# Reordered prologue of the conditioned transformer block: setup loads, modulation sections, weight splits, first projections and first scores interleaved across the engines

A Trainium2 kernel in raw Bass, reviewed for correctness before it was run.

## The reference

~~~python
import numpy as np
import jax
import jax.numpy as jnp
def _softmax(x, axis=-1):
    return jax.nn.softmax(x, axis=axis)
def _gelu(x):
    return jax.nn.gelu(x, approximate=True)
def _silu(x):
    return jax.nn.silu(x)
def _sigmoid(x):
    return jax.nn.sigmoid(x)
def _layernorm(x, axis=-1, eps=1e-05):
    m = jnp.mean(x, axis=axis, keepdims=True)
    v = jnp.var(x, axis=axis, keepdims=True)
    return (x - m) / jnp.sqrt(v + eps)
def _scatter_add(tgt, idx, src, axis=0):
    return tgt.at[idx].add(src)
def _segment_sum(src, seg, n):
    return jax.ops.segment_sum(src, seg, n)
kernel_name = 'mk_cond_seq_d1_seqx_r2_440f1b'
def setup_inputs(seed: int=0):
    np.random.seed(seed)
    _w = jnp.asarray
    def _rec_inputs():
        import jax
        import jax.numpy as jnp
        _rk = jax.random.key(seed)
        x = 1.648e-05 + 1 * jax.random.normal(jax.random.fold_in(_rk, 1), (8, 512, 576), jnp.float32)
        _lenS = 512 - jax.random.randint(jax.random.fold_in(_rk, 7), (8,), 0, max(1, 512 // 4) + 1, jnp.int32)
        _lenS2 = 512 - jax.random.randint(jax.random.fold_in(_rk, 8), (8,), 0, max(1, 512 // 4) + 1, jnp.int32)
        cond_1152 = 0.00914911 + 1.00357 * jax.random.normal(jax.random.fold_in(_rk, 11), (8, 576), jnp.float32)
        return (x, cond_1152)
    x, cond_1152 = _rec_inputs()
    def _L0_cond_setup():
        import math
        import jax, jax.numpy as jnp
        import numpy as np
        B, T, D = (8, 512, 576)
        H = 16
        E = 4
        EPS = 1e-06
        def _layer_norm(x):
            mu = jnp.mean(x, axis=-1, keepdims=True)
            var = jnp.mean(jnp.square(x - mu), axis=-1, keepdims=True)
            return (x - mu) * jax.lax.rsqrt(var + EPS)
        def _modulate(x, shift, scale):
            return x * (1.0 + scale) + shift
        def _attention(y, qkv_w, qkv_b, out_w, out_b):
            b, t, d = y.shape
            hd = d // H
            qkv = y @ qkv_w + qkv_b
            q, k, v = jnp.split(qkv, 3, axis=-1)
            q = q.reshape(b, t, H, hd).transpose(0, 2, 1, 3)
            k = k.reshape(b, t, H, hd).transpose(0, 2, 1, 3)
            v = v.reshape(b, t, H, hd).transpose(0, 2, 1, 3)
            scores = jnp.einsum('bhqd,bhkd->bhqk', q, k) / math.sqrt(hd)
            attn = jax.nn.softmax(scores, axis=-1)
            out = jnp.einsum('bhqk,bhkd->bhqd', attn, v)
            out = out.transpose(0, 2, 1, 3).reshape(b, t, d)
            return out @ out_w + out_b
        key = jax.random.key(seed)
        ks = jax.random.split(key, 12)
        std = 0.02
        return {'x': jax.random.normal(ks[0], (B, T, D), dtype=jnp.float32), 'c': jax.random.normal(ks[1], (B, D), dtype=jnp.float32), 'qkv_w': jax.random.normal(ks[2], (D, 3 * D), dtype=jnp.float32) * std, 'qkv_b': jnp.zeros((3 * D,), dtype=jnp.float32), 'out_w': jax.random.normal(ks[3], (D, D), dtype=jnp.float32) * std, 'out_b': jnp.zeros((D,), dtype=jnp.float32), 'w1': jax.random.normal(ks[4], (D, E * D), dtype=jnp.float32) * std, 'b1': jnp.zeros((E * D,), dtype=jnp.float32), 'w2': jax.random.normal(ks[5], (E * D, D), dtype=jnp.float32) * std, 'b2': jnp.zeros((D,), dtype=jnp.float32), 'ada_w': jax.random.normal(ks[6], (D, 6 * D), dtype=jnp.float32) * std, 'ada_b': jnp.zeros((6 * D,), dtype=jnp.float32)}
    _L0_cond_all = _L0_cond_setup()
    _L0_cond_in = {k: v for k, v in _L0_cond_all.items() if k in ('qkv_w', 'qkv_b', 'out_w', 'out_b', 'w1', 'b1', 'w2', 'b2', 'ada_w', 'ada_b')}
    del _L0_cond_all
    return {'x': x, 'cond_1152': cond_1152, 'L0_cond_qkv_w': _L0_cond_in['qkv_w'], 'L0_cond_qkv_b': _L0_cond_in['qkv_b'], 'L0_cond_out_w': _L0_cond_in['out_w'], 'L0_cond_out_b': _L0_cond_in['out_b'], 'L0_cond_w1': _L0_cond_in['w1'], 'L0_cond_b1': _L0_cond_in['b1'], 'L0_cond_w2': _L0_cond_in['w2'], 'L0_cond_b2': _L0_cond_in['b2'], 'L0_cond_ada_w': _L0_cond_in['ada_w'], 'L0_cond_ada_b': _L0_cond_in['ada_b']}
def reference(x, cond_1152, L0_cond_qkv_w, L0_cond_qkv_b, L0_cond_out_w, L0_cond_out_b, L0_cond_w1, L0_cond_b1, L0_cond_w2, L0_cond_b2, L0_cond_ada_w, L0_cond_ada_b):
    import jax
    import jax.numpy as jnp
    def _L0_cond_ref(x, c, qkv_w, qkv_b, out_w, out_b, w1, b1, w2, b2, ada_w, ada_b):
        import math
        import jax, jax.numpy as jnp
        import numpy as np
        B, T, D = (8, 512, 576)
        H = 16
        E = 4
        EPS = 1e-06
        def _layer_norm(x):
            mu = jnp.mean(x, axis=-1, keepdims=True)
            var = jnp.mean(jnp.square(x - mu), axis=-1, keepdims=True)
            return (x - mu) * jax.lax.rsqrt(var + EPS)
        def _modulate(x, shift, scale):
            return x * (1.0 + scale) + shift
        def _attention(y, qkv_w, qkv_b, out_w, out_b):
            b, t, d = y.shape
            hd = d // H
            qkv = y @ qkv_w + qkv_b
            q, k, v = jnp.split(qkv, 3, axis=-1)
            q = q.reshape(b, t, H, hd).transpose(0, 2, 1, 3)
            k = k.reshape(b, t, H, hd).transpose(0, 2, 1, 3)
            v = v.reshape(b, t, H, hd).transpose(0, 2, 1, 3)
            scores = jnp.einsum('bhqd,bhkd->bhqk', q, k) / math.sqrt(hd)
            attn = jax.nn.softmax(scores, axis=-1)
            out = jnp.einsum('bhqk,bhkd->bhqd', attn, v)
            out = out.transpose(0, 2, 1, 3).reshape(b, t, d)
            return out @ out_w + out_b
        mods = (jax.nn.silu(c) @ ada_w + ada_b)[:, None, :]
        m0, m1, m2, m3, m4, m5 = jnp.split(mods, 6, axis=-1)
        y = _modulate(_layer_norm(x), m0, m1)
        x = x + m2 * _attention(y, qkv_w, qkv_b, out_w, out_b)
        y = _modulate(_layer_norm(x), m3, m4)
        y = jax.nn.gelu(y @ w1 + b1, approximate=True)
        x = x + m5 * (y @ w2 + b2)
        return x
    x = _L0_cond_ref(x, cond_1152, L0_cond_qkv_w, L0_cond_qkv_b, L0_cond_out_w, L0_cond_out_b, L0_cond_w1, L0_cond_b1, L0_cond_w2, L0_cond_b2, L0_cond_ada_w, L0_cond_ada_b)
    return x
_drawn_inputs = setup_inputs
def setup_inputs(seed=0):
    import zlib
    import numpy as np
    out = dict(_drawn_inputs(seed))
    spreads = {'L0_cond_qkv_b': (0.0, 0.574),
     'L0_cond_out_b': (0.0, 0.1),
     'L0_cond_b1': (0.0, 0.452),
     'L0_cond_b2': (0.0, 0.286),
     'L0_cond_ada_b': (0.0, 0.1)}
    factors = {}
    for name, (base, spread) in spreads.items():
        noise = np.random.default_rng([zlib.crc32(name.encode()), seed]).standard_normal(out[name].shape)
        drawn = base * np.exp(spread * noise) if base else spread * noise
        out[name] = jnp.asarray(drawn.astype(out[name].dtype))
    for name, factor in factors.items():
        out[name] = (out[name] * factor).astype(out[name].dtype)
    return out
~~~

## The kernel before

This version passed the check below.

Parts that the change does not touch are left out, as marked.

~~~python
import concourse.bass as bass
from concourse import mybir
F32 = mybir.dt.float32
F32R = mybir.dt.float32r
ACT = mybir.ActivationFunctionType
ALU = mybir.AluOpType
AX_X = mybir.AxisListType.X
B, T, D = 8, 512, 576
H, HD = 16, 36
E = 4 * D
P = 128
EPS = 1e-6
NT = T // P
NK = 5
TAIL = D - 4 * P
DP = NK * P
NQ = 4
HQ = H // NQ
NC = 2 * D // P
QW = HQ * HD
UN = 2 * H
VW = 2 * HD + 1
MW = HD + 2
HALF = D // 2
NJ = E // P
YA = 256
YB = D - YA
T_BANK = (1, 0, 1, 0, 0)
SCALE = float(HD) ** -0.5
RAW = E
CHUNKS = {0: (0, 1, 2), 1: (3, 4), 2: (5, 6), 3: (7, 8)}
# ... lines 32 to 54 left out
def unit_jobs(has_next):
    jobs = {unit: [] for unit in range(UN)}
    jobs[1], jobs[2], jobs[4] = [("P", NC - 1)], [("V", 1, 2)], [("V", 1, 3)]
    if has_next:
        for k, unit in enumerate((8, 8, 9, 10, 11)):
            jobs[unit].append(("T", k))
    for q in range(NQ if has_next else NQ - 1):
        jobs[8 * q + 6].append(("M", (q + 1) % NQ))
    if has_next:
        for c, unit in enumerate((13, 15, 18, 21, 24, 27, 30)):
            jobs[unit].append(("P", c))
        for t, unit in enumerate((19, 22, 25, 28)):
            jobs[unit].append(("V", 0, t))
    jobs["flush"] = [("P", 7), ("V", 1, 0), ("V", 1, 1)] if has_next else []
    for t in range(NT):
        jobs["flush"] += [("Y", t, 0), ("Y", t, 1)]
    return jobs
def in_order(jobs):
    return [j for k in list(range(UN)) + ["flush"] for j in jobs[k]]
PROLOGUE = ([("T", k) for k in range(NK)] + [("P", c) for c in range(NC - 1)]
            + [("V", 0, t) for t in range(NT)] + [("V", 1, 0), ("V", 1, 1), ("M", 0)])
JOBS = {True: unit_jobs(True), False: unit_jobs(False)}
N_BODY = len(in_order(JOBS[True]))
assert N_BODY % 2 == 0
SCORE_TILES = {0: (0, 1), 1: (2, 3, 4), 2: (5, 6, 7), 3: (8, 9, 10), 4: (11, 12, 13), 5: (14, 15)}
N_SCORE = HQ * NT
PIECE_UNITS = (7, 15, 22, 25, 28)
PIECE_CHUNKS = (1, 5, 9, 13)
class Uses:
    def __init__(self, first, jobs, b=0):
        self.first, self.jobs, self.b = first, jobs, b
    def full(self, job):
        return self.first + self.jobs.index(job) + 1
# ... lines 88 to 92 left out
def body_uses(b, has_next):
    return Uses(b * N_BODY + len(PROLOGUE), in_order(JOBS[has_next]), b)
def conditioned_block(nc, x, cond_t, wqk, bqk, wv, bv, wo, bo, w1, b1, w2, b2, ada_w, ada_b, out):
    base = (nc.sbuf_base + 63) // 64 * 64
    lay = Layout(nc, base)
    sem = nc.alloc_semaphore
    mods = nc.dram_tensor("mods", [6, B, D], F32, kind="Internal").ap()
    qk_scr = nc.dram_tensor("qk_scr", [B, 2, 2 * D, T], F32, kind="Internal").ap()
    x1 = nc.dram_tensor("x1", [B, T, D], F32, kind="Internal").ap()
    bias_o = nc.dram_tensor("bias_o", [D], F32, kind="Internal").ap()
    ident = lay.tile("ident", [P, P])
    stats = lay.tile("stats", [P, NT, 2, 6])
    moments = lay.tile("moments", [P, NT, 2])
    rstd = lay.tile("rstd", [P, NT])
    eps_half = lay.tile("eps_half", [P, 2, NT])
    modt = lay.tile("modt", [P, 2, NK])
    b1_sb = lay.tile("b1_sb", [P, NJ])
    small_at = lay.at
    nident = lay.tile("nident", [P, P])
    merge_f = lay.tile("merge_f", [VW, MW])
    merge = lay.tile("merge", [VW, MW], F32R)
    bqk_sb = lay.tile("bqk_sb", [P, NC])
    rowmax = lay.tile("rowmax", [P, NT, H])
    rden = lay.tile("rden", [P, 4, NT, 1])
    negmax = lay.tile("negmax", [HQ, 2, T], F32R)
    small_end = weights_at = lay.at
    wqk_hi = lay.tile("wqk_hi", [P, NK, 2 * D], F32R)
    wqk_lo = lay.tile("wqk_lo", [P, NK - 1, 2 * D], F32R)
    wv_hi = lay.tile("wv_hi", [P, NK, D], F32R)
    wv_lo = lay.tile("wv_lo", [P, NK - 1, D], F32R)
    y_hi = lay.tile("y_hi", [P, NK, T], F32R)
    y_lo = lay.tile("y_lo", [P, NK, T], F32R)
    y_tmp = lay.tile("y_tmp", [P, 2, T])
    dense = lay.tile("dense", [P, 2, 2, T], F32R)
    v_at = lay.at
    v_sb = lay.tile("v_sb", [P, NT, H, VW], F32R)
    v_end = lay.at
    wo_hi = lay.tile("wo_hi", [P, NK, D], F32R)
    wo_lo = lay.tile("wo_lo", [P, NK - 1, D], F32R)
    attn = lay.tile("attn", [P, NT, DP])
    xt = lay.tile("xt", [P, NT, DP])
    resid_tmp = lay.tile("resid_tmp", [P, D])
    c2_sb = lay.tile("c2_sb", [P, D])
    m2_sb = lay.tile("m2_sb", [P, D])
    pv_hi = lay.tile("pv_hi", [VW, 2, T], F32R)
    pv_at = lay.at
    pv_lo = lay.tile("pv_lo", [VW, 2, T], F32R)
    stacks_at = lay.at
    lay.at = pv_at
    pv_f = lay.tile("pv_f", [VW, 2, T])
    qs, ks = [], []
    for i in range(2):
        qs.append(lay.tile(f"qs{i}", [3 * HD + 2, HQ, T], F32R))
        ks.append(lay.tile(f"ks{i}", [3 * HD + 2, HQ, T], F32R))
    e_at = lay.at
    e_lo = lay.tile("e_lo", [P, 2, 2 * T], F32R)
    e_hi = lay.tile("e_hi", [P, 2, 2 * T], F32R)
    a_end = lay.at
    lay.at = e_at
    e_f = lay.tile("e_f", [P, 2, 2 * T])
    lay.at = e_at
    at_hi = lay.tile("at_hi", [P, 2, NK, P], F32R)
    at_lo = lay.tile("at_lo", [P, 2, NK, P], F32R)
    at_end = lay.at
    lay.at = stacks_at
    raw = [lay.tile(f"raw{i}", [P, NK, D]) for i in range(4)]
    cond_sb = lay.tile("cond_sb", [P, NK, B])
    cond_e = lay.tile("cond_e", [P, NK, B])
    cond_s = lay.tile("cond_s", [P, NK, B])
    bv_sb = lay.tile("bv_sb", [P, NK])
    bo_row = lay.tile("bo_row", [1, D])
    assert lay.at <= a_end <= nc.sbuf_usable_end, (lay.at, a_end)
    lay.at = v_at
    mod_row = lay.tile("mod_row", [B, 2, D])
    adab_sb = lay.tile("adab_sb", [B, 6, D])
    assert lay.at <= v_end
    lay.at = weights_at
    w1_hi = lay.tile("w1_hi", [P, NK, E], F32R)
    w1_lo = lay.tile("w1_lo", [P, NK - 1, E], F32R)
    raw_at = lay.at
    raw_b = lay.tile("raw_b", [P, RAW])
    c5_sb = lay.tile("c5_sb", [P, D])
    assert lay.at <= v_at
    lay.at = raw_at
    xr = lay.tile("xr", [P, NT, D])
    lay.at = v_at
    w2_pieces = [lay.tile(f"w2_piece{m}", [P, 4, 2, D], F32R) for m in range(NJ // 4)]
    assert w2_pieces and lay.at <= stacks_at
    lay.at = stacks_at
    xn = lay.tile("xn", [P, NT, DP])
    assert lay.at <= stacks_at + (e_at - stacks_at) // 2
    z_hi = lay.tile("z_hi", [P, NK, T], F32R)
    z_lo = lay.tile("z_lo", [P, NK, T], F32R)
    assert lay.at <= e_at
    h_hi = lay.tile("h_hi", [P, 2, T], F32R)
    h_lo = lay.tile("h_lo", [P, 2, T], F32R)
    w2_last = [lay.tile(f"w2_last{i}", [P, D], F32R) for i in range(2)]
    assert lay.at >= at_end
    g_f = lay.tile("g_f", [P, 2, T])
    w2_last.append(lay.tile("w2_last2", [P, D], F32R))
    assert lay.at <= nc.sbuf_usable_end
    lay.at = small_at
    m5_sb = lay.tile("m5_sb", [P, D])
    w2_last.append(lay.tile("w2_last3", [P, D], F32R))
# ... lines 197 to 201 left out
    mm = [nc.alloc_psum_tensor(f"mm{i}", [P, 512], F32) for i in range(2)]
    pv = [nc.alloc_psum_tensor(f"pv{i}", [P, 512], F32) for i in range(2)]
    sct = nc.alloc_psum_tensor("sct", [P, 2, 512], F32)
    scs = nc.alloc_psum_tensor("scs", [P, 2, 512], F32)
    y_pair = pv
    y_own = [sct[:, 0, :], sct[:, 1, :], scs[:, 0, :], scs[:, 1, :]]
    def at_psum(t, part):
        return scs[:, t % 2, :] if part == 0 else pv[t % 2][:, 0:P]
    s_const = sem("s_const")
    s_small = sem("s_small")
    s_ada = [sem(f"s_ada{i}") for i in range(2)]
    s_rawk = [sem(f"s_rawk{i}") for i in range(4)]
    s_cond = sem("s_cond")
    s_mod_full = sem("s_mod_full")
    s_mod_row = sem("s_mod_row")
    s_mod_out = [sem(f"s_mod_out{i}") for i in range(2)]
    s_bo_full = sem("s_bo_full")
    s_bo_done = sem("s_bo_done")
    s_bo_out = sem("s_bo_out")
    s_w_hi = sem("s_w_hi")
    s_w_lo = sem("s_w_lo")
    mm_full = sem("mm_full")
    xn_in = sem("xn_in")
    xr_in = sem("xr_in")
    modt_in = sem("modt_in")
# ... lines 227 to 265 left out
    sems_b = {n: sem("b_" + n) for n in (
        "raw w_hi w_lo mm_full xn_in xr_in modt_in m5_in chain var_done rstd_done c5_done"
        " scaled xhat_done ztmp_done zhi_done z_done g_done hhi_done h_done m2_done yo_done"
        " o_add out").split()}
    def gather_mod(eng, section, b, done):
        src = mods[section:section + 2, b, :]
        for n in range(2):
# ... lines 273 to 275 left out
        eng.dma_start(modt[TAIL:P, :, 4:5], tail).then_inc(done, 16)
    def load_rows(eng, dst, src, done):
        eng.dma_start(dst[:, 0:4, :], src[0:4 * P, :].rearrange("(k p) n -> p k n", p=P)).then_inc(done, 16)
        eng.dma_start(dst[0:TAIL, 4, :], src[4 * P:D, :]).then_inc(done, 16)
        eng.dma_start(dst[TAIL:P, 4, :], src[4 * P:D, :]).then_inc(done, 16)
    slow = nc.allow_non_contiguous_dma(reason="a feature to a partition, 5 KB a batch")
    slow.__enter__()
# ... lines 283 to 285 left out
    def _(sp):
        def write_chunk(b, c):
            sp.wait_ge(p_done, b * NC + c + 1)
            sp.dma_start(qk_scr[b, :, c * P:(c + 1) * P, :].rearrange("h p t -> p h t"),
                         f32(dense[:, c % 2, :, :])).then_inc(dense_out[c % 2], 16)
        def load_stack(b, q, half, units=None):
# ... lines 292 to 299 left out
            for dst, first, parts in ((qs[par], 0, (0, 1, 0)), (ks[par], QW, (0, 0, 1))):
                at = 2 * QW * q + first + 2 * half * HD
                for n, part in enumerate(parts):
                    sp.dma_start(f32(dst[n * HD:(n + 1) * HD, heads, :]),
                                 qk_scr[b, part, at:at + 2 * HD, :].rearrange("(i r) t -> r i t", r=HD)
                                 ).then_inc(stack_in[par][half], 16)
        def load_neg(count, q):
            sp.wait_ge(neg_done, count)
            for n in range(2):
                sp.dma_start(f32(qs[q % 2][3 * HD + n:3 * HD + n + 1, :, :]), f32(negmax[:, n, :])
                             ).then_inc(rows_in[q % 2], 16)
        def load_x(b, done):
            for t in range(NT):
                sp.dma_start(xt[:, t, 0:D], x[b, t * P:(t + 1) * P, :]).then_inc(done, 16)
        def load_piece(n):
            if n > 0:
# ... lines 316 to 328 left out
        def load_x1(b):
            for t in range(NT):
                sp.dma_start(xn[:, t, 0:D], x1[b, t * P:(t + 1) * P, :]).then_inc(sems_b["xn_in"], 16)
            gather_mod(sp, 3, b, sems_b["modt_in"])
        for s in dense_out:
            sp.sem_inc(s, 16)
        sp.sem_inc(x1_out, 16)
        load_rows(sp, cond_sb, cond_t, s_small)
        for s in range(6):
            sp.dma_start(adab_sb[:, s, :], ada_b[s * D:(s + 1) * D].partition_broadcast(B)).then_inc(s_small, 16)
        sp.dma_start(bqk_sb[:, :], bqk).then_inc(s_small, 16)
        sp.dma_start(b1_sb[:, :], b1).then_inc(s_small, 16)
        sp.dma_start(bv_sb[:, 0:4], bv[0:4 * P].rearrange("(k p) -> p k", p=P)).then_inc(s_small, 16)
        sp.dma_start(bv_sb[0:TAIL, 4:5], bv[4 * P:D].rearrange("(p o) -> p o", o=1)).then_inc(s_small, 16)
        sp.dma_start(bo_row[:, :], bo.rearrange("(o n) -> o n", o=1)).then_inc(s_small, 16)
        load_rows(sp, raw[0], ada_w[:, 0:D], s_ada[0])
        load_rows(sp, raw[1], ada_w[:, D:2 * D], s_ada[1])
        load_x(0, xn_in)
        for i in range(2):
            load_rows(sp, raw[2 + i], wqk[:, i * D:(i + 1) * D], s_rawk[i])
        for s in range(6):
            sp.wait_ge(s_mod_row, 2 * s + 2)
            sp.dma_start(mods[s], mod_row[:, s % 2, :]).then_inc(s_mod_out[s % 2], 16)
            if s + 2 < 6:
                load_rows(sp, raw[s % 2], ada_w[:, (s + 2) * D:(s + 3) * D], s_ada[s % 2])
            if s == 1:
                for i in range(2):
                    sp.wait_ge(s_mod_out[i], 16)
                gather_mod(sp, 0, 0, modt_in)
        for i, w in enumerate((wv, wo)):
            sp.wait_ge(s_w_hi, i + 1)
            sp.wait_ge(s_w_lo, 2 * i + 2)
            load_rows(sp, raw[2 + i], w, s_rawk[2 + i])
        for i in range(2):
            sp.wait_ge(s_mod_out[i], 48)
        for c in range(3):
            write_chunk(0, c)
        sp.wait_ge(s_w_hi, 4)
        sp.wait_ge(s_w_lo, 8)
        sp.wait_ge(s_bo_done, 2)
        sp.dma_start(bias_o.rearrange("(o n) -> o n", o=1), bo_row[:, :]).then_inc(s_bo_out, 16)
        sp.wait_ge(s_bo_out, 16)
        sp.wait_ge(s_const, 12)
        load_stack(0, 0, 0)
        load_stack(0, 0, 1)
        for c in range(3, 5):
            write_chunk(0, c)
        load_stack(0, 1, 0)
        load_stack(0, 1, 1)
        for c in range(5, NC - 1):
            write_chunk(0, c)
        load_neg(1, 0)
        def body(b, has_next):
            if has_next:
                sp.wait_ge(x1_out, b * 64 + 16)
                load_x(b + 1, xn_in)
                sp.wait_ge(y_done, b * NK + NK)
                gather_mod(sp, 0, b + 1, modt_in)
            write_chunk(b, NC - 1)
            if not has_next:
                for i in range(2):
                    sp.wait_ge(dense_out[i], slot_writes(b, NC - 1 - i) + 16)
                load_piece(0)
            load_stack(b, 2, 0, b * UN)
# ... lines 393 to 397 left out
            load_x(b, xr_in)
            sp.dma_start(m2_sb[:, :], mods[2, b].partition_broadcast(P)).then_inc(m2_in, 16)
            sp.dma_start(c2_sb[:, :], bias_o.partition_broadcast(P)).then_inc(m2_in, 16)
            if not has_next:
                load_piece(1)
# ... lines 403 to 431 left out
            for t in range(NT):
                sp.wait_ge(r_add, b * NT + t + 2)
                sp.dma_start(x1[b, t * P:(t + 1) * P, :], xt[:, t, 0:D]).then_inc(x1_out, 16)
        with sp.Fori(0, B - 1) as b:
            body(b, True)
# ... lines 437 to 446 left out
        def body_b(b, has_next):
            sp.wait_ge(s["out"], b * 64 + 16)
            sp.dma_start(m5_sb[:, :], mods[5, b].partition_broadcast(P)).then_inc(s["m5_in"], 16)
            sp.dma_start(c5_sb[:, :], b2.partition_broadcast(P)).then_inc(s["m5_in"], 16)
            for t in range(NT):
                sp.dma_start(xr[:, t, :], x1[b, t * P:(t + 1) * P, :]).then_inc(s["xr_in"], 16)
# ... lines 453 to 465 left out
    def _(pool):
# ... lines 467 to 471 left out
        for n, (m, v) in enumerate(((ident[:, :], 0.0), (nident[:, :], 0.0), (merge_f[:, :], 0.0),
                                    (eps_half[:, 0, :], EPS), (eps_half[:, 1, :], -0.5))):
            if n:
                pool.wait_ge(s_const, n)
            pool.memset(m, v).then_inc(s_const, 1)
        for n, (m, fill) in enumerate(((ident, 1.0), (nident, -1.0))):
            pool.wait_ge(s_const, 5 + n)
            pool.affine_select(out=m[:, :], in_=m[:, :], compare_op=ALU.not_equal, fill=fill,
                               base=0, pattern=[[-1, P]], channel_multiplier=1).then_inc(s_const, 1)
        pool.wait_ge(s_const, 7)
        pool.affine_select(out=merge_f[:, 0:HD], in_=merge_f[:, 0:HD], compare_op=ALU.not_equal, fill=1.0,
                           base=0, pattern=[[-1, HD]], channel_multiplier=1).then_inc(s_const, 1)
        pool.wait_ge(s_const, 8)
        pool.affine_select(out=merge_f[:, :], in_=merge_f[:, :], compare_op=ALU.not_equal, fill=1.0,
                           base=-HD, pattern=[[-1, MW]], channel_multiplier=1).then_inc(s_const, 1)
        inverse_deviation(1, var_done, rstd_done)
        pool.wait_ge(s_w_hi, 4)
        pool.wait_ge(s_w_lo, 8)
        pool.wait_ge(s_mod_row, 12)
        for i in range(2):
            pool.wait_ge(s_mod_out[i], 48)
        pool.wait_ge(s_bo_out, 16)
        for i in range(2):
            pool.wait_ge(s_const, 10 + i)
            pool.memset(f32(ks[i][96:3 * HD + 2, :, :]), 1.0).then_inc(s_const, 1)
        pool.wait_ge(s_const, 12)
        pool.memset(f32(v_sb[:, :, :, VW - 1:VW]), 1.0).then_inc(s_const, 1)
        pool.sem_inc(r_add, 1)
        def body(b, has_next):
            for h in range(H):
                pool.wait_ge(pvhi_done, b * H + h + 1)
                pool.tensor_tensor(pv_lo[:, h % 2, :], pv_f[:, h % 2, :], f32(pv_hi[:, h % 2, :]), ALU.subtract
                                   ).then_inc(pvlo_done, 1)
                if h == 1 and has_next:
                    inverse_deviation(b + 2, var_done, rstd_done)
                if h == 13 and not has_next:
                    inverse_deviation(1, sems_b["var_done"], sems_b["rstd_done"])
                if h == H // 2 + 2:
                    pool.wait_ge(m2_in, b * 32 + 32)
# ... lines 511 to 513 left out
                if H // 2 + 2 <= h < H // 2 + 2 + NT:
                    t = h - H // 2 - 2
                    pool.tensor_tensor(xt[:, t, 0:D], xt[:, t, 0:D], c2_sb[:, :], ALU.add).then_inc(c2_done, 1)
            for t in range(NT):
                if t == 0:
                    pool.wait_ge(c2_done, b * (NT + 1) + NT + 1)
                pool.wait_ge(yb_done, b * 2 * NT + 2 * t + 3)
                pool.tensor_tensor(xt[:, t, 0:D], xt[:, t, 0:D], resid_tmp[:, :], ALU.add).then_inc(r_add, 1)
        with pool.Fori(0, B - 1) as b:
            body(b, True)
# ... lines 524 to 541 left out
    def _(act):
        def chunk_hi(b, c, uses):
            act.wait_ge(mm_full, uses.full(("P", c)))
            act.wait_ge(dense_out[c % 2], slot_writes(b, c))
            act.activation(dense[:, c % 2, 0, :], mm[uses.bank(("P", c))][:, :], ACT.Identity,
                           bias=bqk_sb[:, c:c + 1]).then_inc(p_hi, 1)
        def v_high(half, t, uses):
            act.wait_ge(mm_full, uses.full(("V", half, t)))
            hd = H // 2
            act.activation(v_sb[:, t, half * hd:(half + 1) * hd, 0:HD],
                           mm[uses.bank(("V", half, t))][:, 0:HALF].rearrange("p (h d) -> p h d", d=HD),
                           ACT.Copy).then_inc(vhi_done, 1)
        def modulate(b, k, uses):
            act.wait_ge(mm_full, uses.full(("T", k)))
            if k == 0:
                act.wait_ge(modt_in, b * 64 + 64)
            if k >= 2:
                act.wait_ge(y_done, b * NK + k - 1)
            act.activation(y_tmp[:, k % 2, :], mm[uses.bank(("T", k))][:, :], ACT.Identity,
                           bias=modt[:, 0, k:k + 1], scale=modt[:, 1, k:k + 1]).then_inc(ytmp_done, 1)
            act.wait_ge(ytmp_done, b * NK + k + 1)
            act.activation(y_hi[:, k, :], y_tmp[:, k % 2, :], ACT.Copy).then_inc(yhi_done, 1)
        act.wait_ge(s_small, 48 + 96 + 80)
        act.activation(cond_e[:, :, :], cond_sb[:, :, :], ACT.Exp, scale=-1.0).then_inc(s_cond, 1)
        for n, (dst, col) in enumerate(((wqk_hi, 0), (wqk_hi, D), (wv_hi, 0), (wo_hi, 0))):
            act.wait_ge(s_rawk[n], 48)
            act.activation(dst[:, :, col:col + D], raw[2 + n % 2][:, :, :], ACT.Copy).then_inc(s_w_hi, 1)
        act.wait_ge(s_const, 9)
        act.activation(merge[:, :], merge_f[:, :], ACT.Copy).then_inc(s_const, 1)
        pro = Uses(0, PROLOGUE)
        for k in range(NK):
            modulate(0, k, pro)
        for c in range(NC - 1):
            chunk_hi(0, c, pro)
        for half, t in [(0, t) for t in range(NT)] + [(1, 0), (1, 1)]:
            v_high(half, t, pro)
        act.wait_ge(mm_full, pro.full(("M", 0)))
        act.activation(negmax[:, 0, :], mm[pro.bank(("M", 0))][0:HQ, :], ACT.Copy).then_inc(neg_hi, 1)
        act.sem_inc(sct_free, 1)
        def head_out(b, h):
            act.wait_ge(pv_done, b * UN + 2 * h + 4)
            if h >= 2:
                act.wait_ge(o_full, b * H + h - 1)
            act.activation(pv_f[:, h % 2, :], pv[h % 2][0:VW, :], ACT.Copy)
            act.activation(pv_hi[:, h % 2, :], pv[h % 2][0:VW, :], ACT.Copy).then_inc(pvhi_done, 1)
        def modulate_b(b, k, full):
            act.wait_ge(sems_b["mm_full"], full)
# ... lines 589 to 596 left out
            act.wait_ge(sems_b["ztmp_done"], b * NK + k + 1)
            act.activation(z_hi[:, k, :], g_f[:, k % 2, :], ACT.Copy).then_inc(sems_b["zhi_done"], 1)
        def piece_high(n):
            act.wait_ge(sems_b["raw"], 16 * (n + 1 + (n >= 4)))
            if n < 5:
                act.activation(w1_hi[:, n, :], raw_b[:, :], ACT.Copy).then_inc(sems_b["w_hi"], 1)
            elif n < 9:
                act.activation(w2_pieces[n - 5][:, :, 0, :], raw_b[:, :].rearrange("p (j n) -> p j n", n=D),
                               ACT.Copy).then_inc(sems_b["w_hi"], 1)
            else:
                act.activation(w2_part(NJ - 2, 0), raw_b[:, 0:D], ACT.Copy)
                act.activation(w2_part(NJ - 1, 0), raw_b[:, D:2 * D], ACT.Copy).then_inc(sems_b["w_hi"], 1)
        def body(b, has_next):
            uses = body_uses(b, has_next)
            for unit in range(UN):
# ... lines 612 to 616 left out
                for job in JOBS[has_next][unit]:
                    if job[0] == "M":
# ... lines 619 to 621 left out
                        act.wait_ge(rows_in[before % 2], b * 64 + 32 * (before // 2) + 32)
                        act.activation(negmax[:, 0, :], mm[uses.bank(job)][0:HQ, :], ACT.Copy).then_inc(neg_hi, 1)
                act.wait_ge(sct_free, n + 2)
                act.activation(e_hi[:, unit % 2, :], e_f[:, unit % 2, :], ACT.Copy).then_inc(ehi_done, 1)
                for job in JOBS[has_next][unit]:
                    if job[0] == "P":
# ... lines 628 to 645 left out
            for t in range(NT):
                if t == 2 and has_next:
                    v_high(1, 1, uses)
                for n, (lo, hi) in enumerate(((0, 4), (4, 5))):
# ... lines 650 to 652 left out
                    act.activation(at_hi[:, t % 2, lo:hi, :], at_psum(t, n).rearrange("p (k t) -> p k t", t=P),
                                   ACT.Copy).then_inc(at_hi_done, 1)
        with act.Fori(0, B - 1) as b:
            body(b, True)
# ... lines 657 to 660 left out
        def body_b(b, has_next):
            for j in range(NJ):
# ... lines 663 to 667 left out
                act.wait_ge(s["g_done"], b * NJ + j + 2)
                act.activation(h_hi[:, j % 2, :], g_f[:, j % 2, :], ACT.Copy).then_inc(s["hhi_done"], 1)
                if isinstance(b, int) and b == 0 and j in PIECE_CHUNKS:
                    piece_high(6 + PIECE_CHUNKS.index(j))
# ... lines 672 to 682 left out
    def _(dve):
        def moments_of(b, tile_in, in_sem, ch, done, t):
            if t == 0:
                dve.wait_ge(in_sem, b * 64 + 64)
# ... lines 687 to 690 left out
            dve.bn_aggr(moments[:, t, :], stats[:, t, :, :]).then_inc(done, 1)
        def normalise(b, tile, rs, sc, done, t):
            if t == 0:
                dve.wait_ge(rs, b * 2 + 2)
# ... lines 695 to 697 left out
            dve.tensor_copy(tile[:, t, D:DP], tile[:, t, 4 * P:D]).then_inc(done, 1)
        def y_low(b, k):
            dve.wait_ge(yhi_done, b * NK + k + 1)
            dve.tensor_tensor(y_lo[:, k, :], y_tmp[:, k % 2, :], f32(y_hi[:, k, :]), ALU.subtract
                              ).then_inc(y_done, 1)
        def chunk_low(b, c, uses):
            dve.wait_ge(p_hi, b * NC + c + 1)
            bank = uses.bank(("P", c))
            dve.scalar_tensor_tensor(dense[:, c % 2, 1, :], mm[bank][:, :], bqk_sb[:, c:c + 1],
                                     f32(dense[:, c % 2, 0, :]), ALU.add, ALU.subtract).then_inc(p_done, 1)
        def v_low(half, t, uses):
            dve.wait_ge(vhi_done, v_count(uses, half, t) + 1)
            heads = slice(half * H // 2, (half + 1) * H // 2)
            dve.tensor_tensor(v_sb[:, t, heads, HD:2 * HD],
                              mm[uses.bank(("V", half, t))][:, 0:HALF].rearrange("p (h d) -> p h d", d=HD),
                              f32(v_sb[:, t, heads, 0:HD]), ALU.subtract).then_inc(v_done, 1)
        def max_of(n, q, tile):
            dve.wait_ge(scs_full, n + 1)
            i, t = divmod(tile, NT)
            dve.tensor_reduce(rowmax[:, t, q * HQ + i:q * HQ + i + 1], scs[:, tile % 2, :], AX_X, ALU.max
                              ).then_inc(scs_free, 1)
        def neg_low(count, q, uses):
            bank = uses.bank(("M", q))
            dve.wait_ge(neg_hi, count)
            dve.tensor_tensor(negmax[:, 1, :], mm[bank][0:HQ, :], f32(negmax[:, 0, :]), ALU.subtract
                              ).then_inc(neg_done, 1)
        dve.sem_inc(yb_done, 1)
        for t in range(NT):
            moments_of(0, xt, xn_in, chain, var_done, t)
        dve.wait_ge(s_cond, 1)
        dve.tensor_scalar(cond_e[:, :, :], cond_e[:, :, :], 1.0, None, ALU.add).then_inc(s_cond, 1)
        dve.wait_ge(s_cond, 2)
        dve.reciprocal(cond_e[:, :, :], cond_e[:, :, :]).then_inc(s_cond, 1)
        dve.wait_ge(s_cond, 3)
        dve.tensor_tensor(cond_s[:, :, :], cond_sb[:, :, :], cond_e[:, :, :], ALU.mult).then_inc(s_cond, 1)
        for t in range(NT):
            normalise(0, xt, rstd_done, scaled, xhat_done, t)
        def mod_half(s, half):
            n = 2 * s + half
            dve.wait_ge(s_mod_full, n + 1)
            if s >= 2 and half == 0:
                dve.wait_ge(s_mod_out[s % 2], 16 * (s // 2))
            cols = slice(half * HALF, (half + 1) * HALF)
            one = 1.0 if s in (1, 4) else 0.0
            dve.scalar_tensor_tensor(mod_row[:, s % 2, cols], scs[0:B, half, 0:HALF], one,
                                     adab_sb[:, s, cols], ALU.add, ALU.add).then_inc(s_mod_row, 1)
        def weights_low(n):
            dst, hi, col = ((wqk_lo, wqk_hi, 0), (wqk_lo, wqk_hi, D), (wv_lo, wv_hi, 0), (wo_lo, wo_hi, 0))[n]
            r = raw[2 + n % 2]
            dve.wait_ge(s_w_hi, n + 1)
            dve.tensor_tensor(dst[:, :, col:col + D], r[:, 0:4, :], f32(hi[:, 0:4, col:col + D]), ALU.subtract
                              ).then_inc(s_w_lo, 1)
            dve.tensor_tensor(hi[TAIL:P, 4, col:col + D], r[TAIL:P, 4, :], f32(hi[TAIL:P, 4, col:col + D]),
                              ALU.subtract).then_inc(s_w_lo, 1)
        for s in range(2):
            mod_half(s, 0)
            mod_half(s, 1)
        weights_low(0)
        weights_low(1)
        pro = Uses(0, PROLOGUE)
        for s in range(2, 6):
            mod_half(s, 0)
            mod_half(s, 1)
        weights_low(2)
        weights_low(3)
        for k in range(NK):
            y_low(0, k)
        for c in range(3):
            chunk_low(0, c, pro)
        for half in range(2):
            cols = slice(half * HALF, (half + 1) * HALF)
            dve.wait_ge(s_bo_full, half + 1)
            dve.tensor_tensor(bo_row[:, cols], pv[half][0:1, 0:HALF], bo_row[:, cols], ALU.add).then_inc(s_bo_done, 1)
        for c in range(3, NC - 1):
            chunk_low(0, c, pro)
        for half, t in [(0, t) for t in range(NT)] + [(1, 0), (1, 1)]:
            if t == 0:
                dve.wait_ge(s_const, 13)
            v_low(half, t, pro)
        for n in range(N_SCORE):
            max_of(n, 0, n)
        neg_low(1, 0, pro)
        def norm(b, h):
            dve.wait_ge(o_full, b * H + h + 1)
            src = pv[h % 2][:, 0:NT * 64].rearrange("p (t c) -> p t c", c=64)
            dve.reciprocal(rden[:, h % 4, :, :], src[:, :, HD:HD + 1]).then_inc(rden_done, 1)
            dve.wait_ge(rden_done, b * H + h + 1)
            dve.tensor_tensor(attn[:, :, h * HD:(h + 1) * HD], src[:, :, 0:HD],
                              rden[:, h % 4, :, :].to_broadcast([P, NT, HD]), ALU.mult).then_inc(o_done, 1)
# ... lines 787 to 935 left out
    def _(pe):
        def bank_free(uses, job):
# ... lines 938 to 946 left out
            elif kind == "P":
                pe.wait_ge(p_done, p_batch(uses, n) * NC + n + 1)
            elif kind == "V":
                pe.wait_ge(v_done, v_count(uses, n, last[2]) + 1)
# ... lines 951 to 954 left out
        def split_product(acc, w_hi, w_lo, y_h, y_l, chunks=range(NK), before=None):
# ... lines 956 to 961 left out
            return last
        def project(b, c, uses, part=None):
            job = ("P", c)
            if part != 1:
# ... lines 966 to 975 left out
        def project_v(half, t, uses):
# ... lines 977 to 987 left out
            pe.matmul(acc, y_hi[:, 4, toks], wv_hi[:, 4, cols], start=False, stop=False)
            pe.matmul(acc, y_lo[:, 4, toks], wv_hi[:, 4, cols], start=False, stop=True).then_inc(mm_full, 1)
        def transpose_y(k, uses):
            job = ("T", k)
# ... lines 992 to 995 left out
            last.then_inc(mm_full, 1)
        def scores(n, q, tile):
            if not (isinstance(n, int) and n < 2):
                pe.wait_ge(scs_free, n - 1)
# ... lines 1000 to 1004 left out
            bank = uses.bank(job)
            bank_free(uses, job)
            for t in range(NT):
                last = pe.matmul(mm[bank][0:HQ, t * P:(t + 1) * P], rowmax[:, t, q * HQ:(q + 1) * HQ],
                                 nident[:, :], start=True, stop=True)
            last.then_inc(mm_full, 1)
        pe.wait_ge(s_cond, 4)
        for s in range(6):
            pe.wait_ge(s_ada[s % 2], 48 * (s // 2 + 1))
            for half in range(2):
                if s >= 1:
                    pe.wait_ge(s_mod_row, 2 * s - 1 + half)
                for k in range(NK):
                    rows = P if k < NK - 1 else TAIL
                    last = pe.matmul(scs[0:B, half, 0:HALF], cond_s[0:rows, k, :],
                                     raw[s % 2][0:rows, k, half * HALF:(half + 1) * HALF],
                                     start=(k == 0), stop=(k == NK - 1))
                last.then_inc(s_mod_full, 1)
        pro = Uses(0, PROLOGUE)
        pe.wait_ge(s_const, 7)
        pe.wait_ge(xhat_done, NT)
        for k in range(NK):
            transpose_y(k, pro)
        pe.wait_ge(s_w_lo, 4)
        for c in range(3):
            project(0, c, pro)
        pe.wait_ge(s_rawk[3], 48)
        for half in range(2):
            for k in range(NK):
                rows = P if k < NK - 1 else TAIL
                last = pe.matmul(pv[half][0:1, 0:HALF], bv_sb[0:rows, k:k + 1],
                                 raw[3][0:rows, k, half * HALF:(half + 1) * HALF],
                                 start=(k == 0), stop=(k == NK - 1))
            last.then_inc(s_bo_full, 1)
        for c in range(3, NC - 1):
            project(0, c, pro)
        pe.wait_ge(s_w_lo, 6)
        for half, t in [(0, t) for t in range(NT)] + [(1, 0), (1, 1)]:
            project_v(half, t, pro)
        pe.wait_ge(stack_in[0][0], 96)
        pe.wait_ge(stack_in[0][1], 96)
        pe.wait_ge(s_mod_row, 12)
        for n in range(N_SCORE):
            scores(n, 0, n)
        pe.wait_ge(scs_free, N_SCORE)
        maxima(0, pro)
        pe.sem_inc(sct_full, 1)
        pe.sem_inc(pv_done, 2)
        pe.wait_ge(s_w_lo, 8)
        pe.wait_ge(s_const, 13)
        pe.wait_ge(v_done, NT + 2)
        pe.wait_ge(s_bo_done, 2)
        pe.wait_ge(neg_done, 1)
        def product(b, unit):
            h, pair = divmod(unit, 2)
            pe.wait_ge(elo_done, b * UN + unit + 1)
            if pair == 0 and h >= 2:
                pe.wait_ge(o_done, b * (H + 1) + h - 1)
            for kk in range(2):
                for part, e in enumerate((e_hi, e_lo)):
                    last = pe.matmul(pv[h % 2][0:VW, :], v_sb[:, 2 * pair + kk, h, :],
                                     e[:, unit % 2, kk * T:(kk + 1) * T],
# ... lines 1067 to 1076 left out
        def transpose_b(b, k):
            bank = T_BANK[k]
            if k == 0:
                pe.wait_ge(sems_b["xhat_done"], b * NT + NT)
            if k >= 2:
                pe.wait_ge(sems_b["ztmp_done"], b * NK + (1, 2, 4)[k - 2])
# ... lines 1083 to 1087 left out
        def body(b, has_next):
            uses = body_uses(b, has_next)
            for unit in range(UN):
# ... lines 1091 to 1093 left out
                if u == 0:
                    for half in range(2):
                        pe.wait_ge(stack_in[par][half], b * 192 + 96 * (q // 2) + 96)
                    pe.wait_ge(rows_in[par], b * 64 + 32 * (q // 2) + 32)
                if unit == 0:
# ... lines 1099 to 1110 left out
                if ("M", nq) in JOBS[has_next][unit]:
                    pe.wait_ge(scs_free, sn + N_SCORE)
                    maxima(nq, uses)
                if unit % 2 == 0 and unit >= 4:
                    merge_head(b, unit // 2 - 2)
                nb = b if q < 3 else b + 1
                if u in (0, 3) and tiles:
                    pe.wait_ge(stack_in[nq % 2][u // 3], nb * 192 + 96 * (nq // 2) + 96)
                for tile in tiles[:1]:
                    scores(sn + tile, nq, tile)
                for job in JOBS[has_next][unit]:
# ... lines 1122 to 1125 left out
                    elif job[0] == "T":
                        if job[1] == 0:
                            pe.wait_ge(xhat_done, b * NT + 2 * NT)
                        transpose_y(job[1], uses)
                for job in JOBS[has_next].get(unit + 1, ()):
# ... lines 1131 to 1185 left out
        body(B - 1, False)
        pe.wait_ge(mm_full, len(PROLOGUE) + N_BODY * (B - 1) + len(in_order(JOBS[False])))
        pe.sem_inc(a_over, 1)
        s = sems_b
# ... lines 1190 to 1240 left out
def kernel(**inputs):
# ... lines 1242 to 1257 left out
    for name, v in laid.items():
        v = _np.ascontiguousarray(v)
        arrays[f"in_{name}"] = v
        args.append(nc.dram_tensor(f"in_{name}", v.shape, _mybir.dt.from_np(v.dtype), kind="ExternalInput").ap())
    args.append(nc.dram_tensor("out_x", (B, T, D), F32, kind="ExternalOutput").ap())
# ... lines 1263 to 1266 left out
~~~

## The change

The change shortens the prologue by starting each engine on work as soon as its own inputs are present. Small loads get separate semaphores, and the six modulation sections are spread between the transposes, the first projections and the output-bias product. The first sixteen score tiles are issued three after each V projection. Projection chunk 7 moves behind the row-maximum job, so the first scores and maxima need not wait for it.

~~~diff
--- before.py
+++ after.py
@@ -70,15 +70,17 @@
         jobs["flush"] += [("Y", t, 0), ("Y", t, 1)]
     return jobs
 def in_order(jobs):
     return [j for k in list(range(UN)) + ["flush"] for j in jobs[k]]
-PROLOGUE = ([("T", k) for k in range(NK)] + [("P", c) for c in range(NC - 1)]
-            + [("V", 0, t) for t in range(NT)] + [("V", 1, 0), ("V", 1, 1), ("M", 0)])
+V_FIRST = [(0, t) for t in range(NT)] + [(1, 0), (1, 1)]
+PROLOGUE = ([("T", k) for k in range(NK)] + [("P", c) for c in range(NC - 2)]
+            + [("V",) + v for v in V_FIRST] + [("M", 0), ("P", NC - 2)])
 JOBS = {True: unit_jobs(True), False: unit_jobs(False)}
 N_BODY = len(in_order(JOBS[True]))
 assert N_BODY % 2 == 0
 SCORE_TILES = {0: (0, 1), 1: (2, 3, 4), 2: (5, 6, 7), 3: (8, 9, 10), 4: (11, 12, 13), 5: (14, 15)}
 N_SCORE = HQ * NT
+SCORES_WITH_V = 3
 PIECE_UNITS = (7, 15, 22, 25, 28)
 PIECE_CHUNKS = (1, 5, 9, 13)
 class Uses:
     def __init__(self, first, jobs, b=0):
@@ -207,8 +209,10 @@
     y_own = [sct[:, 0, :], sct[:, 1, :], scs[:, 0, :], scs[:, 1, :]]
     def at_psum(t, part):
         return scs[:, t % 2, :] if part == 0 else pv[t % 2][:, 0:P]
     s_const = sem("s_const")
+    s_cond_in = sem("s_cond_in")
+    s_adab = sem("s_adab")
     s_small = sem("s_small")
     s_ada = [sem(f"s_ada{i}") for i in range(2)]
     s_rawk = [sem(f"s_rawk{i}") for i in range(4)]
     s_cond = sem("s_cond")
@@ -332,53 +336,55 @@
             gather_mod(sp, 3, b, sems_b["modt_in"])
         for s in dense_out:
             sp.sem_inc(s, 16)
         sp.sem_inc(x1_out, 16)
-        load_rows(sp, cond_sb, cond_t, s_small)
-        for s in range(6):
-            sp.dma_start(adab_sb[:, s, :], ada_b[s * D:(s + 1) * D].partition_broadcast(B)).then_inc(s_small, 16)
+        load_rows(sp, cond_sb, cond_t, s_cond_in)
+        load_rows(sp, raw[0], ada_w[:, 0:D], s_ada[0])
+        sp.dma_start(adab_sb[:, :, :].rearrange("p s d -> p (s d)"), ada_b.partition_broadcast(B)).then_inc(s_adab, 16)
+        load_rows(sp, raw[1], ada_w[:, D:2 * D], s_ada[1])
+        load_x(0, xn_in)
+        for i in range(2):
+            load_rows(sp, raw[2 + i], wqk[:, i * D:(i + 1) * D], s_rawk[i])
         sp.dma_start(bqk_sb[:, :], bqk).then_inc(s_small, 16)
         sp.dma_start(b1_sb[:, :], b1).then_inc(s_small, 16)
         sp.dma_start(bv_sb[:, 0:4], bv[0:4 * P].rearrange("(k p) -> p k", p=P)).then_inc(s_small, 16)
         sp.dma_start(bv_sb[0:TAIL, 4:5], bv[4 * P:D].rearrange("(p o) -> p o", o=1)).then_inc(s_small, 16)
         sp.dma_start(bo_row[:, :], bo.rearrange("(o n) -> o n", o=1)).then_inc(s_small, 16)
-        load_rows(sp, raw[0], ada_w[:, 0:D], s_ada[0])
-        load_rows(sp, raw[1], ada_w[:, D:2 * D], s_ada[1])
-        load_x(0, xn_in)
-        for i in range(2):
-            load_rows(sp, raw[2 + i], wqk[:, i * D:(i + 1) * D], s_rawk[i])
-        for s in range(6):
+        def next_section(s):
             sp.wait_ge(s_mod_row, 2 * s + 2)
             sp.dma_start(mods[s], mod_row[:, s % 2, :]).then_inc(s_mod_out[s % 2], 16)
-            if s + 2 < 6:
-                load_rows(sp, raw[s % 2], ada_w[:, (s + 2) * D:(s + 3) * D], s_ada[s % 2])
             if s == 1:
                 for i in range(2):
                     sp.wait_ge(s_mod_out[i], 16)
                 gather_mod(sp, 0, 0, modt_in)
+            if s + 2 < 6:
+                load_rows(sp, raw[s % 2], ada_w[:, (s + 2) * D:(s + 3) * D], s_ada[s % 2])
+        next_section(0)
+        next_section(1)
         for i, w in enumerate((wv, wo)):
             sp.wait_ge(s_w_hi, i + 1)
             sp.wait_ge(s_w_lo, 2 * i + 2)
             load_rows(sp, raw[2 + i], w, s_rawk[2 + i])
-        for i in range(2):
-            sp.wait_ge(s_mod_out[i], 48)
+        next_section(2)
         for c in range(3):
             write_chunk(0, c)
-        sp.wait_ge(s_w_hi, 4)
-        sp.wait_ge(s_w_lo, 8)
+        for s in range(3, 6):
+            next_section(s)
         sp.wait_ge(s_bo_done, 2)
         sp.dma_start(bias_o.rearrange("(o n) -> o n", o=1), bo_row[:, :]).then_inc(s_bo_out, 16)
         sp.wait_ge(s_bo_out, 16)
-        sp.wait_ge(s_const, 12)
+        sp.wait_ge(s_const, 11)
         load_stack(0, 0, 0)
         load_stack(0, 0, 1)
         for c in range(3, 5):
             write_chunk(0, c)
+        sp.wait_ge(s_const, 12)
         load_stack(0, 1, 0)
         load_stack(0, 1, 1)
-        for c in range(5, NC - 1):
+        for c in range(5, NC - 2):
             write_chunk(0, c)
         load_neg(1, 0)
+        write_chunk(0, NC - 2)
         def body(b, has_next):
             if has_next:
                 sp.wait_ge(x1_out, b * 64 + 16)
                 load_x(b + 1, xn_in)
@@ -486,16 +492,16 @@
                            base=-HD, pattern=[[-1, MW]], channel_multiplier=1).then_inc(s_const, 1)
         inverse_deviation(1, var_done, rstd_done)
         pool.wait_ge(s_w_hi, 4)
         pool.wait_ge(s_w_lo, 8)
-        pool.wait_ge(s_mod_row, 12)
-        for i in range(2):
-            pool.wait_ge(s_mod_out[i], 48)
-        pool.wait_ge(s_bo_out, 16)
+        pool.wait_ge(s_mod_full, 12)
+        pool.wait_ge(s_bo_full, 2)
         for i in range(2):
             pool.wait_ge(s_const, 10 + i)
             pool.memset(f32(ks[i][96:3 * HD + 2, :, :]), 1.0).then_inc(s_const, 1)
         pool.wait_ge(s_const, 12)
+        for i in range(2):
+            pool.wait_ge(s_mod_out[i], 48)
         pool.memset(f32(v_sb[:, :, :, VW - 1:VW]), 1.0).then_inc(s_const, 1)
         pool.sem_inc(r_add, 1)
         def body(b, has_next):
             for h in range(H):
@@ -560,24 +566,34 @@
             act.activation(y_tmp[:, k % 2, :], mm[uses.bank(("T", k))][:, :], ACT.Identity,
                            bias=modt[:, 0, k:k + 1], scale=modt[:, 1, k:k + 1]).then_inc(ytmp_done, 1)
             act.wait_ge(ytmp_done, b * NK + k + 1)
             act.activation(y_hi[:, k, :], y_tmp[:, k % 2, :], ACT.Copy).then_inc(yhi_done, 1)
-        act.wait_ge(s_small, 48 + 96 + 80)
+        act.wait_ge(s_cond_in, 48)
         act.activation(cond_e[:, :, :], cond_sb[:, :, :], ACT.Exp, scale=-1.0).then_inc(s_cond, 1)
-        for n, (dst, col) in enumerate(((wqk_hi, 0), (wqk_hi, D), (wv_hi, 0), (wo_hi, 0))):
+        def weights_high(n):
+            dst, col = ((wqk_hi, 0), (wqk_hi, D), (wv_hi, 0), (wo_hi, 0))[n]
             act.wait_ge(s_rawk[n], 48)
             act.activation(dst[:, :, col:col + D], raw[2 + n % 2][:, :, :], ACT.Copy).then_inc(s_w_hi, 1)
-        act.wait_ge(s_const, 9)
-        act.activation(merge[:, :], merge_f[:, :], ACT.Copy).then_inc(s_const, 1)
+        weights_high(0)
+        weights_high(1)
         pro = Uses(0, PROLOGUE)
         for k in range(NK):
             modulate(0, k, pro)
-        for c in range(NC - 1):
+        act.wait_ge(s_small, 80)
+        for c in range(3):
             chunk_hi(0, c, pro)
-        for half, t in [(0, t) for t in range(NT)] + [(1, 0), (1, 1)]:
+        weights_high(2)
+        weights_high(3)
+        act.wait_ge(s_const, 9)
+        act.activation(merge[:, :], merge_f[:, :], ACT.Copy).then_inc(s_const, 1)
+        for c in range(3, NC - 2):
+            chunk_hi(0, c, pro)
+        act.wait_ge(s_const, 13)
+        for half, t in V_FIRST:
             v_high(half, t, pro)
         act.wait_ge(mm_full, pro.full(("M", 0)))
         act.activation(negmax[:, 0, :], mm[pro.bank(("M", 0))][0:HQ, :], ACT.Copy).then_inc(neg_hi, 1)
+        chunk_hi(0, NC - 2, pro)
         act.sem_inc(sct_free, 1)
         def head_out(b, h):
             act.wait_ge(pv_done, b * UN + 2 * h + 4)
             if h >= 2:
@@ -721,18 +737,14 @@
             dve.wait_ge(neg_hi, count)
             dve.tensor_tensor(negmax[:, 1, :], mm[bank][0:HQ, :], f32(negmax[:, 0, :]), ALU.subtract
                               ).then_inc(neg_done, 1)
         dve.sem_inc(yb_done, 1)
-        for t in range(NT):
-            moments_of(0, xt, xn_in, chain, var_done, t)
         dve.wait_ge(s_cond, 1)
         dve.tensor_scalar(cond_e[:, :, :], cond_e[:, :, :], 1.0, None, ALU.add).then_inc(s_cond, 1)
         dve.wait_ge(s_cond, 2)
         dve.reciprocal(cond_e[:, :, :], cond_e[:, :, :]).then_inc(s_cond, 1)
         dve.wait_ge(s_cond, 3)
         dve.tensor_tensor(cond_s[:, :, :], cond_sb[:, :, :], cond_e[:, :, :], ALU.mult).then_inc(s_cond, 1)
-        for t in range(NT):
-            normalise(0, xt, rstd_done, scaled, xhat_done, t)
         def mod_half(s, half):
             n = 2 * s + half
             dve.wait_ge(s_mod_full, n + 1)
             if s >= 2 and half == 0:
@@ -748,36 +760,47 @@
             dve.tensor_tensor(dst[:, :, col:col + D], r[:, 0:4, :], f32(hi[:, 0:4, col:col + D]), ALU.subtract
                               ).then_inc(s_w_lo, 1)
             dve.tensor_tensor(hi[TAIL:P, 4, col:col + D], r[TAIL:P, 4, :], f32(hi[TAIL:P, 4, col:col + D]),
                               ALU.subtract).then_inc(s_w_lo, 1)
-        for s in range(2):
-            mod_half(s, 0)
-            mod_half(s, 1)
+        pro = Uses(0, PROLOGUE)
+        dve.wait_ge(s_adab, 16)
+        mod_half(0, 0)
+        mod_half(0, 1)
+        for t in range(NT):
+            moments_of(0, xt, xn_in, chain, var_done, t)
+        mod_half(1, 0)
+        mod_half(1, 1)
+        for t in range(NT):
+            normalise(0, xt, rstd_done, scaled, xhat_done, t)
         weights_low(0)
         weights_low(1)
-        pro = Uses(0, PROLOGUE)
-        for s in range(2, 6):
-            mod_half(s, 0)
-            mod_half(s, 1)
+        for k in range(NK):
+            y_low(0, k)
+        mod_half(2, 0)
+        mod_half(2, 1)
+        for c in range(3):
+            chunk_low(0, c, pro)
         weights_low(2)
         weights_low(3)
-        for k in range(NK):
-            y_low(0, k)
-        for c in range(3):
-            chunk_low(0, c, pro)
+        mod_half(3, 0)
+        mod_half(3, 1)
+        dve.wait_ge(s_small, 80)
         for half in range(2):
             cols = slice(half * HALF, (half + 1) * HALF)
             dve.wait_ge(s_bo_full, half + 1)
             dve.tensor_tensor(bo_row[:, cols], pv[half][0:1, 0:HALF], bo_row[:, cols], ALU.add).then_inc(s_bo_done, 1)
-        for c in range(3, NC - 1):
+        for s in (4, 5):
+            mod_half(s, 0)
+            mod_half(s, 1)
+        for c in range(3, NC - 2):
             chunk_low(0, c, pro)
-        for half, t in [(0, t) for t in range(NT)] + [(1, 0), (1, 1)]:
-            if t == 0:
-                dve.wait_ge(s_const, 13)
+        dve.wait_ge(s_const, 13)
+        for i, (half, t) in enumerate(V_FIRST):
             v_low(half, t, pro)
-        for n in range(N_SCORE):
-            max_of(n, 0, n)
+            for n in range(SCORES_WITH_V * i, min(SCORES_WITH_V * (i + 1), N_SCORE)):
+                max_of(n, 0, n)
         neg_low(1, 0, pro)
+        chunk_low(0, NC - 2, pro)
         def norm(b, h):
             dve.wait_ge(o_full, b * H + h + 1)
             src = pv[h % 2][:, 0:NT * 64].rearrange("p (t c) -> p t c", c=64)
             dve.reciprocal(rden[:, h % 4, :, :], src[:, :, HD:HD + 1]).then_inc(rden_done, 1)
@@ -1007,10 +1030,9 @@
             for t in range(NT):
                 last = pe.matmul(mm[bank][0:HQ, t * P:(t + 1) * P], rowmax[:, t, q * HQ:(q + 1) * HQ],
                                  nident[:, :], start=True, stop=True)
             last.then_inc(mm_full, 1)
-        pe.wait_ge(s_cond, 4)
-        for s in range(6):
+        def section(s):
             pe.wait_ge(s_ada[s % 2], 48 * (s // 2 + 1))
             for half in range(2):
                 if s >= 1:
                     pe.wait_ge(s_mod_row, 2 * s - 1 + half)
@@ -1019,41 +1041,52 @@
                     last = pe.matmul(scs[0:B, half, 0:HALF], cond_s[0:rows, k, :],
                                      raw[s % 2][0:rows, k, half * HALF:(half + 1) * HALF],
                                      start=(k == 0), stop=(k == NK - 1))
                 last.then_inc(s_mod_full, 1)
+        pe.wait_ge(s_cond, 4)
+        section(0)
+        section(1)
         pro = Uses(0, PROLOGUE)
         pe.wait_ge(s_const, 7)
         pe.wait_ge(xhat_done, NT)
         for k in range(NK):
             transpose_y(k, pro)
+        section(2)
         pe.wait_ge(s_w_lo, 4)
         for c in range(3):
             project(0, c, pro)
+        section(3)
         pe.wait_ge(s_rawk[3], 48)
+        pe.wait_ge(s_small, 80)
         for half in range(2):
             for k in range(NK):
                 rows = P if k < NK - 1 else TAIL
                 last = pe.matmul(pv[half][0:1, 0:HALF], bv_sb[0:rows, k:k + 1],
                                  raw[3][0:rows, k, half * HALF:(half + 1) * HALF],
                                  start=(k == 0), stop=(k == NK - 1))
             last.then_inc(s_bo_full, 1)
-        for c in range(3, NC - 1):
+        section(4)
+        section(5)
+        for c in range(3, NC - 2):
             project(0, c, pro)
         pe.wait_ge(s_w_lo, 6)
-        for half, t in [(0, t) for t in range(NT)] + [(1, 0), (1, 1)]:
+        pe.wait_ge(s_mod_row, 12)
+        for i, (half, t) in enumerate(V_FIRST):
             project_v(half, t, pro)
-        pe.wait_ge(stack_in[0][0], 96)
-        pe.wait_ge(stack_in[0][1], 96)
-        pe.wait_ge(s_mod_row, 12)
-        for n in range(N_SCORE):
-            scores(n, 0, n)
+            if i == 0:
+                pe.wait_ge(stack_in[0][0], 96)
+                pe.wait_ge(stack_in[0][1], 96)
+            for n in range(SCORES_WITH_V * i, min(SCORES_WITH_V * (i + 1), N_SCORE)):
+                scores(n, 0, n)
         pe.wait_ge(scs_free, N_SCORE)
         maxima(0, pro)
+        project(0, NC - 2, pro)
         pe.sem_inc(sct_full, 1)
         pe.sem_inc(pv_done, 2)
         pe.wait_ge(s_w_lo, 8)
         pe.wait_ge(s_const, 13)
         pe.wait_ge(v_done, NT + 2)
+        pe.wait_ge(p_done, NC - 1)
         pe.wait_ge(s_bo_done, 2)
         pe.wait_ge(neg_done, 1)
         def product(b, unit):
             h, pair = divmod(unit, 2)
~~~

## The check

The check is the build for the chip, then a run in the instruction-level simulator with its race detector on. The run must end, and the outputs must be finite and agree with the reference within bounds. The ways it can end:

A. it passes
B. a data race: two accesses to the same memory (SBUF, PSUM or DRAM) that nothing orders, a PSUM bank conflict among them
C. a semaphore race: a wait that different increments can meet, or an increment or clear that is not ordered with a wait and can change what the wait sees
D. deadlock or hang: instructions wait on each other for ever, whether the build finds the cycle, the simulator stops, or the run times out
E. NaN or inf turns up in an output or on the way
F. wrong values: finite, but they differ from the reference by more than the check allows
G. a read of memory that was never written or still holds another tile's data, or an access out of bounds
H. the build refuses the kernel: no space, an operand or instruction that the hardware rules do not allow, or a check of the builder such as low-precision accumulation
I. the chip stops the program with an error

## The review, before the run

**Job order and `mm` banks.** `PROLOGUE` still has 20 entries: T0–4, P0–6, six V, M0, P7. PE issues them in that order, so `mm_full` reaches 12 after P6, 18 after the V jobs, 19 after M0 and 20 after P7. ACT consumes them in the same order. The last two bank users are now M0 (18) and P7 (19). PE waits `neg_done` 1 and the new `pe.wait_ge(p_done, NC - 1)`, which is 8, before the body reuses those banks. The opening lines of `bank_free` are not shown, but these explicit waits cover the handoff.

**Deadlock.** The long chains close as follows.
- Section 2 needs `s_ada[0]` 96, which SP loads in `next_section(0)`, and `s_mod_row` 4, which DVE produces before `normalise`.
- `chunk_hi(2)` needs chunk 0 written. SP reaches that after `next_section(2)` (`s_mod_row` 6), and DVE runs `mod_half(2)` before `chunk_low(0)`.
- Section 5 needs `s_ada[1]` 144 from `next_section(3)`. That needs `s_mod_row` 8 and `p_done` 3, both earlier in DVE order.
- `chunk_hi(5)` needs chunk 3 written, behind SP's wait for `s_const` 11. Pool needs `s_w_hi` 4, `s_w_lo` 8, `s_mod_full` 12, `s_bo_full` 2 and ACT's merge copy. All of these precede chunk 3 on their engines.
- ACT's wait for `s_const` 13 needs `s_mod_out` 48 on both slots, which SP issues before the stacks.
- P7 needs chunk 5 written, and nothing before it waits on P7.

**Overlaid SBUF.** With `stacks_at` as zero, raw0 covers bytes 0–11520, raw1 to 23040, raw2 to 34560 and raw3 to 46080. `ks[0]` covers 8192–16384 and `ks[1]` covers 24576–32768.
- The Pool memsets therefore hit raw0/raw1 and raw2. `s_mod_full` 12 proves PE has finished with raw0/raw1; `s_w_hi` 4 and `s_w_lo` 8 cover raw2. Dropping `s_bo_out` there is safe, since `bo_row` lies in the `e_hi` range.
- `load_stack(0, 0, …)` waits `s_const` 11 (`ks[0]` set), and `load_stack(0, 1, …)` waits 12 (`ks[1]` set).
- `mod_row` and `adab_sb` lie under `v_sb`. Pool waits `s_mod_out` 48 before its `v_sb` memset. ACT and DVE wait `s_const` 13 before writing V.
- `e_hi` over `bo_row`: SP waits `s_bo_out` before the stacks, and PE waits `stack_in`.

**DRAM `mods`.** SP lost its own wait for 48, so this place deserves the least trust.
- Sections 0 and 1 are waited for in `next_section(1)`.
- Section 2 is complete before `s_mod_row` 9, since `mod_half(4, 0)` waits `s_mod_out[0]` 32. SP waits `s_mod_row` 10.
- Section 3 follows likewise through `mod_half(5, 0)`.
- Sections 4 and 5 reach SP through Pool, `s_const` 13, DVE, `neg_done` and `load_neg(1, 0)`, all before the body reads them.

**Semaphores.** `s_cond_in` is three DMAs, 48. `s_small` is five, 80. `s_adab` is one, 16. DVE reads `bqk_sb` in `chunk_low` before its own `s_small` wait, but `p_hi` comes from ACT after ACT's wait. `s_const` goes 9 (Pool), 10 (ACT), 11–13 (Pool), each increment ordered by a wait. `dense_out` slot order is unchanged, with chunk 7 still after chunk 5.

**PSUM `scs`.** A section half waits for the previous `mod_half` on that bank. Scores 0 and 1 have no `scs_free` wait, but `pe.wait_ge(s_mod_row, 12)` precedes them. Batches of three over six V jobs give 3+3+3+3+3+1 = 16 tiles, the same ranges on PE and DVE. `scores(2)` waits for `max_of(0)`, which DVE runs after `v_low` of the same V job, already issued by PE. The Trainium skill's PSUM page says groups in different banks do not disturb each other, and V (in `mm`) and scores (in `scs`) are separate.

**Shapes.** `adab_sb` flattened is [8, 3456], contiguous, matching `ada_b.partition_broadcast(B)`.

**Numerics.** The operands and arithmetic are unchanged; only their order moves.

Remaining risk is an omitted line that depends on the old order or the old `s_small` total of 224.

A 86%, B 4%, C 2%, D 4%, E 0.5%, F 1.5%, G 1%, H 0.8%, I 0.2%

Forecast: A

## The result

The version passed the check.

## Which parts matter

Each of these was run through the same check:

- the change without its part at lines 1028 to 1056 (from `pe.wait_ge(s_w_lo, 4)`) of the kernel before: deadlocked ("DeadlockException: Deadlock detected! / simulate(): machine quiescent with 40 timeline(s) still parked — deadlock: /   core 0 I-1284: parked on SemWait { wait: SyncWait { sync_type: semaphore, id: 120, ant_name: Some("mm_full"), wait_mode: sem_ge_imm, wait_value: Some(8), wait_reg: None }, receive_overhead_ns: 4 }")

## Why

The change moves the order of work on the engines and splits, moves or drops some waits; the handoffs traced below are still covered.

**The PE order and the DVE order must match.** The run with a part left out bears on this. It keeps `section(0)` and `section(1)` but restores the old PE code from `pe.wait_ge(s_w_lo, 4)`. Sections 2 to 5 are then defined and never called, so `s_mod_full` stops at 4. Read from the code, the stop goes as follows:
- DVE goes through `weights_low(0)`, `weights_low(1)` and the `y_low` loop, then `mod_half(2, 0)`. Its `dve.wait_ge(s_mod_full, n + 1)` needs 5. `chunk_low(0, 0, pro)` comes later in its code.
- PE has issued five transposes and P0 and P1, so `mm_full` is 7. With two `mm` banks, P2 should wait for P0's bank, through `pe.wait_ge(p_done, p_batch(uses, n) * NC + n + 1)`, which is 1. DVE would supply that later.
- ACT's `chunk_hi(0, 2, pro)` waits for job index 7 plus 1, which is 8. The tool shows `mm_full` with `wait_value: Some(8)`.

The producer is therefore missing, not merely late. In the full change, `section(2)` stands before the first three projections. Placing it after them would close a real cycle between PE and DVE (not run).

**Scores and maxima.** PE issues up to three scores after each `project_v`, and DVE runs the same ranges after each `v_low`, both from `SCORES_WITH_V`. The total is 3+3+3+3+3+1 = 16. Had DVE kept all `max_of` calls after the V loop, PE would stop at the third score, which needs `scs_free` 1. DVE would stop at the second `v_low`, whose projection lies behind that score (not run).

**`v_sb` over `mod_row`.** `mod_row` takes the first 4608 bytes of `v_sb`, inside token tile 0 of 4672 bytes. PE's wait for `s_mod_row` 12 proves that DVE has filled the rows, not that the DMA has read the last two sections. Pool waits for `s_mod_out` 48 on both slots before the memset, and `act.wait_ge(s_const, 13)` carries this to ACT. Without Pool's wait, its memset of `v_sb` could overwrite rows being sent to `mods` (not run).

**Stacks over `raw`.** `ks[0]` lies in raw0 and raw1, and `ks[1]` in raw2. Pool's waits for `s_mod_full` 12, `s_w_hi` 4 and `s_w_lo` 8 show that those reads are over. The memset rows 96 to 109 overlap the loaded rows, so the load must follow the memset. SP waits for `s_const` 11 before stack 0 and 12 before stack 1.

**`mods` in DRAM.** SP dropped its waits for 48. Sections 2 and 3 are still proved written by the `s_mod_out` waits in `mod_half(4, 0)` and `mod_half(5, 0)`. Sections 4 and 5 reach SP through Pool, `s_const` 13, DVE and `neg_done` in `load_neg(1, 0)`.

**`mm` banks at the seam.** `PROLOGUE` stays at 20 jobs, so the base of `body_uses` and the bank parity are unchanged. Its last job is now P7 instead of M0. The added `pe.wait_ge(p_done, NC - 1)` waits for P7's reader beside the old `neg_done` wait.

**Not settled.** The part left out removes work as well as order, and spans all of PE's later prologue. No run isolates the `s_const` waits, the `p_done` wait or the score batches. The bank rule for P2 is read from a partly printed `bank_free`.

## On a chip

The simulator pass covers ordering and values in its model, and no chip run is shown. The Trainium skill's page on PSUM says that overlapping accesses by two engines to one bank and quadrant raise an error and can corrupt data on a chip; the waits on `p_done`, `neg_done`, `scs_free`, `s_mod_full` and `s_mod_row` are among those that must keep them apart. Whether the prologue is in fact shorter there rests on nothing shown.

## The review in hindsight

The forecast was right. The deciding step was the deadlock section, which set the long chains of waits against their producers in code order. Its line "DVE runs `mod_half(2)` before `chunk_low(0)`" names the very link that the run with the part left out breaks: without `section(2)`, DVE never reaches the low half of chunk 0.

The overlay figures also hold: raw buffers of 11520 bytes against stacks of 8192 bytes give the overlaps that Pool's waits cover. The path for `mods`, named as the place deserving least trust, was closed through real waits.

The review checked the score batches for equal ranges and showed that `scores(2)` depends on `max_of(0)`. It did not note that the next `v_low` cannot run before PE passes that score. That is an omission of reasoning, not an error.

## What to carry to other kernels

When work is spread between other jobs on one engine, write the sequences of its producers and consumers side by side and find, for each wait, the increment that meets it. The run with PE's old code reported a wait on `mm_full` 8, with 40 timelines parked, while by the code the missing increments were of `s_mod_full`, so follow a reported wait back through each engine's program order to the first missing producer. Moving one engine's half of a reordering without the other can hang the kernel even when each half reads well alone.
